# A change to a kernel

A Trainium2 kernel in Tile. Each change is traced through the code before it is run; then its result is given, and at the end why.

## The inputs

From the reference program:

~~~python
kernel_name = 'mk_prb_d1_jaxref_r8_fd708a'
_drawn_inputs = setup_inputs
def setup_inputs(seed: int=0):
    np.random.seed(seed)
    _w = jnp.asarray
    def _L0_attn_setup():
        import jax, jax.numpy as jnp
        import numpy as np
        N_HEADS = 16
        LOCAL_WINDOW = 64
        ROPE_BASE = 10000.0
        def _rotate_half(x):
            x1 = x[..., 0::2]
            x2 = x[..., 1::2]
            return jnp.stack((-x2, x1), axis=-1).reshape(x.shape)
        def _rope_cache(T, hd, dtype):
            half = hd // 2
            inv_freq = 1.0 / ROPE_BASE ** (jnp.arange(half, dtype=dtype) / half)
            t = jnp.arange(T, dtype=dtype)
            freqs = t[:, None] * inv_freq[None, :]
            cos = jnp.repeat(jnp.cos(freqs), 2, axis=-1)
            sin = jnp.repeat(jnp.sin(freqs), 2, axis=-1)
            return (cos, sin)
        key = jax.random.key(seed)
        k1, k2, k3, k4 = jax.random.split(key, 4)
        B, T, C = (2, 256, 128)
        x = jax.random.normal(k1, (B, T, C), dtype=jnp.float32)
        Wqkv = jax.random.normal(k2, (3 * C, C), dtype=jnp.float32) * 0.02
        Wproj = jax.random.normal(k3, (C, C), dtype=jnp.float32) * 0.02
        bproj = jax.random.normal(k4, (C,), dtype=jnp.float32) * 0.02
        return {'x': x, 'Wqkv': Wqkv, 'Wproj': Wproj, 'bproj': bproj}
    _L0_attn_in = _L0_attn_setup()
    def _L0_ffn_setup():
        import jax, jax.numpy as jnp
        import numpy as np
        NUM_EXPERTS = 8
        TOP_K = 2
        D = 128
        H = 4 * D
        B, S = (4, 256)
        key = jax.random.key(seed)
        ks = jax.random.split(key, 8)
        s = 0.02
        return {'x': jax.random.normal(ks[0], (B, S, D), dtype=jnp.float32), 'gate_w': jax.random.normal(ks[1], (NUM_EXPERTS, D), dtype=jnp.float32) * s, 'gate_b': jnp.zeros((NUM_EXPERTS,), dtype=jnp.float32), 'w1': jax.random.normal(ks[2], (NUM_EXPERTS, D, H), dtype=jnp.float32) * s, 'b1': jnp.zeros((NUM_EXPERTS, H), dtype=jnp.float32), 'w2': jax.random.normal(ks[3], (NUM_EXPERTS, H, D), dtype=jnp.float32) * s, 'b2': jnp.zeros((NUM_EXPERTS, D), dtype=jnp.float32)}
    _L0_ffn_in = _L0_ffn_setup()
    _d = {'L0_attn_x': _L0_attn_in['x'], 'L0_attn_Wqkv': _L0_attn_in['Wqkv'], 'L0_attn_Wproj': _L0_attn_in['Wproj'], 'L0_attn_bproj': _L0_attn_in['bproj'], 'L0_ffn_gate_w': _L0_ffn_in['gate_w'], 'L0_ffn_gate_b': _L0_ffn_in['gate_b'], 'L0_ffn_w1': _L0_ffn_in['w1'], 'L0_ffn_b1': _L0_ffn_in['b1'], 'L0_ffn_w2': _L0_ffn_in['w2'], 'L0_ffn_b2': _L0_ffn_in['b2']}
    _x0 = _d['L0_attn_x']
    _d['L0_attn_x'] = jax.random.normal(jax.random.fold_in(jax.random.key(seed), 1), (32, 256, 128), dtype=_x0.dtype)
    del _x0
    return _d
def setup_inputs(seed=0):
    import zlib
    import numpy as np
    out = dict(_drawn_inputs(seed))
    spreads = {'L0_ffn_gate_b': (0.0, 0.1), 'L0_ffn_b1': (0.0, 0.48), 'L0_ffn_b2': (0.0, 0.1)}
    factors = {'L0_attn_Wqkv': 6.39, 'L0_attn_Wproj': 6.27, 'L0_attn_bproj': 2.773}
    for name, (base, spread) in spreads.items():
        noise = np.random.default_rng([zlib.crc32(name.encode()), seed]).standard_normal(out[name].shape)
        drawn = base * np.exp(spread * noise) if base else spread * noise
        out[name] = jnp.asarray(drawn.astype(out[name].dtype))
    for name, factor in factors.items():
        out[name] = (out[name] * factor).astype(out[name].dtype)
    return out
~~~

## The kernel

This version passes the check below. Parts that the changes do not touch are left out, as marked.

~~~python
import math
from contextlib import ExitStack
import numpy as np
import concourse.bass as bass
import concourse.tile as tile
from concourse import mybir
from concourse.masks import make_identity
from concourse._compat import with_exitstack
F32 = mybir.dt.float32
I32 = mybir.dt.int32
BF16 = mybir.dt.bfloat16
AF = mybir.ActivationFunctionType
ALU = mybir.AluOpType
AX = mybir.AxisListType
PSUM = bass.MemoryType.PSUM
P = 128
NH = 16
HD = 8
WIN = 64
T = 256
NE = 8
EPS = 1e-5
ROPE_BASE = 10000.0
NEG = -1.0e30
TB = 512
# ... lines 26 to 31 stand in the diff
C_MK = 256
C_PICK = 448
C_COS = 704
C_SIN = 960
# ... lines 36 to 45 stand in the diff
    c = np.zeros((P, C_ALL), f)
    p = np.arange(P)
    e = np.arange(NE)
    c[:, C_PRE : C_PRE + P] = p[:, None] < p[None, :]
    c[:, C_TIE : C_TIE + NE] = NE - e
# ... lines 51 to 57 stand in the diff
    c[:, C_MQ : C_MQ + 2 * HB] = np.where(ok & (k >= HB), f(0), f(NEG))
    c[:, C_MQ + 2 * HB : C_MQ + 4 * HB] = np.where(ok, f(0), f(NEG))
    q = np.arange(HB)[None, :]
    c[:, C_MK : C_MK + HB] = np.where(q >= r, f(0), f(NEG))
    c[:, C_MK + HB : C_MK + 2 * HB] = np.where(q <= r, f(0), f(NEG))
    c[:, C_MK + 2 * HB : C_MK + 3 * HB] = NEG
    for i in range(4):
        at = C_PICK + HB * i
        c[:HB, at : at + HB] = np.eye(HB, dtype=f)
        c[HB + 3 * i : HB + 3 * i + 3, at : at + HB] = 1
    half = HD // 2
# ... lines 69 to 75 stand in the diff
    ctx: ExitStack,
    tc: tile.TileContext,
    x: bass.AP,
    wqkv: bass.AP,
    wproj: bass.AP,
    bproj: bass.AP,
    gate_w: bass.AP,
    gate_b: bass.AP,
    w1: bass.AP,
    b1: bass.AP,
    w2: bass.AP,
    b2: bass.AP,
    cst: bass.AP,
    zero: bass.AP,
    out: bass.AP,
):
    nc = tc.nc
    B, _, D = x.shape
    H = w1.shape[2]
# ... lines 95 to 100 stand in the diff
    def kept(name, shape, dtype=F32):
        return keep.tile(shape, dtype, tag=name, name=name)
    EN = mybir.EngineType
    ctx.enter_context(
        tc.manual_schedule(engines={EN.PE, EN.DVE, EN.Activation, EN.SP, EN.Pool})
    )
    pools = ExitStack()
    def pool(name, bufs, **kw):
        return pools.enter_context(tc.tile_pool(name=name, bufs=bufs, **kw))
    fixed, work = pool("fixed", 1), pool("work", 2)
    ps_m, ps_s = pool("ps_m", 2, space=PSUM), pool("ps_s", 1, space=PSUM)
    ps_y = pool("ps_y", 2, space=PSUM)
    early = ExitStack()
    xnp = early.enter_context(tc.tile_pool(name="xnp", bufs=1))
    small = early.enter_context(tc.tile_pool(name="small", bufs=2))
    xns = [xnp.tile([P, NT, ROW], F32, tag=f"xn{u}", name=f"xn{u}") for u in range(NU)]
    raw = ExitStack()
    rawp = raw.enter_context(tc.tile_pool(name="raw", bufs=1))
# ... lines 119 to 126 stand in the diff
        nc.sync.dma_start(
            out=xu, in_=xf[u * TB : (u + 1) * TB, :].rearrange("(n p) d -> p n d", p=P)
# ... lines 129 to 160 stand in the diff
        for t in range(3):
            nc.tensor.transpose(pw[:, t * D : (t + 1) * D], wqkv_n[:, t, :], ident)
        nc.vector.tensor_copy(wT[:, 2, :], pw[:, 2 * D : 3 * D])
        for t in range(2):
# ... lines 165 to 187 stand in the diff
    pick_i = kept("pick_i", [NR, 4, HB], BF16)
    own, nxt, non = (slice(C_MK + HB * n, C_MK + HB * (n + 1)) for n in range(3))
    def masks():
        nc.vector.tensor_copy(
            mq, c[:, C_MQ : C_MQ + 4 * HB].rearrange("p (n k) -> p n k", n=2)
        )
        nc.vector.tensor_copy(unit2[0:HB, :], ident[0:HB, 0:HB])
        nc.vector.tensor_copy(unit2[HB:P, :], ident[HB:P, HB:P])
        nc.vector.tensor_copy(unit, ident)
        nc.vector.tensor_copy(
            pick_i, c[0:NR, C_PICK : C_PICK + 4 * HB].rearrange("p (i k) -> p i k", i=4)
        )
    def norm(u, small, misc):
        st = small.tile([P, NT, 6], F32, tag="st", name=f"st{u}")
        mv = small.tile([P, NT, 2], F32, tag="mv", name=f"mv{u}")
# ... lines 203 to 212 stand in the diff
        xn = xns[u]
        for n in range(NT):
            nc.scalar.activation(
# ... lines 216 to 222 stand in the diff
            nc.tensor.transpose(pt[:, n * P : (n + 1) * P], xn[:, n, 0:D], ident)
        nc.scalar.copy(xnT[u], pt)
        yield
        pg = misc(f"pg{u}")
        for n in range(NT):
            nc.tensor.matmul(
                pg[:, n * NE : (n + 1) * NE], lhsT=xnT[u][:, n * P : (n + 1) * P],
                rhs=gwT, start=True, stop=True,
            )
        nc.vector.tensor_add(
            w_all[:, u * NT : (u + 1) * NT, :],
# ... lines 234 to 334 stand in the diff
        at = C_ROW + 64 * k + NT * u
        nc.gpsimd.tensor_copy(xns[u][:, :, D].bitcast(I32), c[:, at : at + NT])
    def spread_tile(n, k):
        spread.append(
            nc.gpsimd.indirect_dma_start(
                out=xs_d,
                out_offset=bass.IndirectOffsetOnAxis(ap=slot[:, n, k : k + 1], axis=0),
                in_=xns[n // NT][:, n % NT, :],
                in_offset=None,
            )
        )
    def apart(transfers, name):
# ... lines 347 to 349 left out
        for t in transfers:
            tc.declare_no_dep(t, group=name, reason="rows of their own")
    class Attention:
        def __init__(self, us, pools):
            self.us = us
# ... lines 355 to 364 stand in the diff
            nc.gpsimd.memset(vst, 1.0)
            self.vsts.append(vst)
            km = fixed.tile([P, 4, HB + T], F32, tag=f"km{n}", name=f"km{n}")
            nc.gpsimd.memset(km, 0.0)
            self.kms.append(km)
            qm = fixed.tile([P, 4, T], F32, tag=f"qm{n}", name=f"qm{n}")
            nc.gpsimd.memset(qm, 0.0)
            self.qms.append(qm)
        def masks(self, n):
            fixed = self.fixed
            pair = []
# ... lines 376 to 382 stand in the diff
                pair.append(rs)
            self.rss.append(pair)
        def misc(self, name, dtype=F32):
            return self.ps_m.tile(
                [P, 2048 // mybir.dt.size(dtype)], dtype, tag="misc", name=name
            )
        def project(self, u, t):
# ... lines 390 to 403 stand in the diff
            a = self.qk[z // 2, t][:, z % 2, :]
            to = (self.qms, self.kms)[t][z % 3]
            at = HB * t
            for s in range(4):
                nc.sync.dma_start(out=to[s::4, s, at : at + T], in_=a[s::4, :])
        def v(self, z):
            u, t0 = z // 2, z % 2 * T
            pv = self.misc(f"pv{z}")
            for n in range(2):
                nc.tensor.matmul(
                    pv[:, n * P : (n + 1) * P],
                    lhsT=xnT[u][:, t0 + n * P : t0 + (n + 1) * P],
                    rhs=wT[:, 2, :], start=True, stop=True,
                )
            for rows, tiles, frm in (
                (slice(0, P), slice(0, 2), slice(0, 2)),
                (slice(0, HB), slice(2, 3), slice(1, 2)),
                (slice(HB, P), slice(2, 3), slice(0, 1)),
            ):
                flat = self.vsts[z % 3][rows, tiles].rearrange("p n i o k -> p (n i o k)")
                step = flat.ap[-1][0]
                n = tiles.stop - tiles.start
                nc.scalar.copy(
                    bass.AP(
                        tensor=flat.tensor, offset=flat.offset,
                        ap=[flat.ap[0], [64 * step, 4 * n], [48 * step, 2], [step, 16]],
                    ),
                    pv[rows, frm.start * P : frm.stop * P].rearrange(
                        "p (i o k) -> p i o k", o=2, k=16
                    ),
                )
        def high(self, z, m, ip):
            q, km = self.qk[z // 2, 0][:, z % 2, :], self.kms[z % 3]
            ps = self.ps_s.tile([P, 2, 4, P], F32, tag="sh", name=f"sh{z}_{m}{ip}")
            def masks():
                for ii in range(2):
                    half = slice(HB * ii, HB * ii + HB)
                    for h in range(2):
                        which = 0 if m == 0 and h == 0 else 1
                        nc.tensor.matmul(
                            ps[HB * h : HB * h + HB, ii, :, :],
                            lhsT=unit2[half, :],
                            rhs=mq[half, which, :].unsqueeze(1).to_broadcast([HB, 4, 2 * HB]),
                            start=True, stop=False, skip_group_check=True,
                        )
# ... lines 449 to 468 left out
            return masks, scores, drain
        def parts(self, z):
            mx = self.seqs[z]["mx"]
            pc = self.work.tile([P, 2, 4, 4, 3], BF16, tag="pc", name=f"pc{z}")
            at = [pc[:, :, :, :, n].rearrange("p m s i -> p m i s") for n in range(3)]
            rest = self.work.tile([P, 2, 4, 4], F32, tag="rest", name=f"rest{z}")
# ... lines 475 to 493 left out
        def less(self, z, n, ip):
            k, qm, rs = self.qk[z // 2, 1][:, z % 2, :], self.qms[z % 3], self.rss[z % 2]
            ps = self.ps_s.tile([P, 2, 4, P], F32, tag="sl", name=f"sl{z}_{n}{ip}")
            def masks():
                for ii in range(2):
                    for e in range(2):
                        nc.tensor.matmul(
                            ps[HB * e : HB * e + HB, ii, :, :],
                            lhsT=pick_i[:, 2 * ip + ii, :],
                            rhs=rs[e][:, :, n * P : (n + 1) * P],
                            start=True, stop=False, skip_group_check=True,
                        )
# ... lines 506 to 518 left out
            def drain():
                pr = self.work.tile([P, 2, 4, P], F32, tag="pr", name=f"pr{z}_{n}{ip}", bufs=3)
                nc.scalar.activation(pr, ps, AF.Exp, scale=1.0 / math.sqrt(HD))
                self.seqs[z]["pr", n, ip] = pr
            return masks, scores, drain
# ... lines 524 to 542 left out
        def divide(self, z):
            flat = self.seqs[z]["yt"].rearrange("p s n k -> p (s n k)")
# ... lines 545 to 562 left out
        def end(self, z):
            u, b, yT = z // 2, z % 2, self.seqs.pop(z)["yT"]
            po = self.misc(f"pj{z}")
            for n in range(2):
                nc.tensor.matmul(
                    po[:, n * D : (n + 1) * D], lhsT=yT[:, n * P : (n + 1) * P], rhs=wpT,
                    start=True, stop=True,
                )
            self.ended.add(z)
            xb = xs[u][:, 2 * b : 2 * b + 2, :]
            nc.vector.tensor_add(xb, po[:, 0 : 2 * D].rearrange("p (n d) -> p n d", d=D), xb)
            self.past.append(xb[0:1, 0, 0:1])
        def run(self, beside):
            us = self.us
            first, stop = 2 * us[0], 2 * us[-1] + 2
            for z in range(first, stop + 4):
                def live(y):
                    return first <= y < stop
                for r in range(4):
                    hi = self.high(z, r // 2, r % 2) if live(z) else None
# ... lines 583 to 589 stand in the diff
                        going = [g for g in going if next(g, going) is not going]
# ... lines 591 to 611 stand in the diff
                        if live(z):
                            self.alone(z, 0)
# ... lines 614 to 639 stand in the diff
            tc.tile_pool(name="hid", bufs=2) as hid,
# ... lines 641 to 650 stand in the diff
                z = wt.tile([P, NHC, D], F32, tag="w2", name=f"w2_{b}")
                nc.sync.dma_start(
# ... lines 653 to 659 stand in the diff
                for n in range(2):
                    nc.tensor.transpose(pt[:, n * P : (n + 1) * P], x[:, n, 0:D], ident)
                xT = io.tile([P, BT], F32, tag="xT", name=f"xgT{b}")
                nc.vector.tensor_copy(xT, pt)
                at = io.tile([P, 2], I32, tag="at", name=f"at{b}", bufs=4)
                nc.vector.tensor_copy(at, x[:, :, D].bitcast(I32))
                return xT, at
            def up(b, xT, a):
                h = hid.tile([P, NHC, BT], F32, tag="h", name=f"h{b}")
                for k, tag in ((0, "sh"), (2, "sl")):
                    ph = ps_s.tile([P, 2, 4, P], F32, tag=tag, name=f"ph{b}_{k}").rearrange(
                        "p o s t -> p (o s t)"
                    )
                    for j in range(2):
                        nc.tensor.matmul(
                            ph[:, j * BT : (j + 1) * BT],
                            lhsT=a[:, (k + j) * P : (k + j + 1) * P], rhs=xT,
                            start=True, stop=True,
                        )
# ... lines 679 to 685 stand in the diff
                po = ps_y.tile([P, 4, P], F32, tag="y", name=f"po{b}").rearrange(
                    "p s t -> p (s t)"
                )[:, 0 : 2 * D].rearrange("p (n d) -> p n d", n=2)
                for n in range(2):
                    for k in range(NHC):
                        nc.tensor.matmul(
                            po[:, n, :], lhsT=h[:, k, n * P : (n + 1) * P], rhs=z[:, k, :],
                            start=(k == 0), stop=(k == NHC - 1),
                        )
                y = io.tile([P, 2, D], F32, tag="y", name=f"yg{b}", bufs=4)
                nc.vector.tensor_add(y, po, bias.unsqueeze(1).to_broadcast([P, 2, D]))
                for n in range(2):
                    returned.append(
                        nc.gpsimd.indirect_dma_start(
                            out=ys_d,
                            out_offset=bass.IndirectOffsetOnAxis(ap=at[:, n : n + 1], axis=0),
                            in_=y[:, n, :],
                            in_offset=None,
                        )
# ... lines 705 to 710 stand in the diff
                now, to = xT, at
                if b + 1 < NB:
                    xT, at = turn(b + 1, ahead[0][0])
                h = up(b, now, a)
                if last is not None:
                    down(*last)
                if b + 4 < NB:
                    ahead.append(load(b + 4))
                last = (b, h, z, bias, to)
            down(*last)
    late = ExitStack()
    def collect(fin):
        def rows(u):
            y = fin.tile([P, 2, NT, D], F32, tag="yc", name=f"yc{u}", bufs=3)
            for k in range(2):
                at = k * B * T + u * TB
# ... lines 727 to 732 left out
        for u in range(NU):
# ... lines 734 to 739 left out
            for j in range(0, NT, 2):
                for i in (j, j + 1):
                    for k in range(2):
                        nc.scalar.mul(y[:, k, i, :], y[:, k, i, :], wts[:, u * NT + i, k : k + 1])
                two = slice(j, j + 2)
                nc.gpsimd.tensor_add(r[:, two, :], y[:, 0, two, :], xs[u][:, two, :])
                nc.gpsimd.tensor_add(r[:, two, :], y[:, 1, two, :], r[:, two, :])
                yield
            nc.sync.dma_start(
# ... lines 749 to 801 stand in the diff
    late.close()
    pools.close()
_INS = [
    "L0_attn_x", "L0_attn_Wqkv", "L0_attn_Wproj", "L0_attn_bproj", "L0_ffn_gate_w",
# ... lines 806 to 808 left out
def kernel(**inputs):
# ... lines 810 to 816 left out
    for name, a in given.items():
        arrays[f"in_{name}_dram"] = a
        args.append(
            nc.dram_tensor(
# ... lines 821 to 823 left out
    for i, (shape, dtype) in enumerate(_OUTS):
        dt = mybir.dt.from_np(np.dtype(dtype))
        args.append(nc.dram_tensor(f"out_{i}_dram", shape, dt, kind="ExternalOutput").ap())
# ... lines 827 to 830 left out
~~~

## The check

Each version is built for the chip and then run in the instruction-level simulator with its race detector on. The run must end, and the outputs must be finite and agree with the reference within bounds. A version can fail by a data race, a semaphore race, a deadlock, NaN or inf, wrong values, a read of memory that it has not written, or a refusal by the build. The simulator fills memory that was never written with NaN and refuses most reads of bytes that still belong to an earlier tile. Tile gives a tile its slot at its first write; tiles of one tag take their slots in the order in which the code first writes them, while other ready work may be reordered; a deadlock over slots is found when the kernel is built.

## Change 1, to the kernel above

~~~diff
--- before.py
+++ after.py
@@ -26,6 +26,8 @@
 NT = TB // P
 BT = 256
 NB = 71
+ER = 8192 + BT
+NG = 4
 HB = 64
 NR = HB + 12
 C_MQ = 0
@@ -36,10 +38,12 @@
 C_PRE = 1216
 C_TIE = 1344
 C_NUM = 1352
-C_BLK = 1360
+C_BASE = 1360
+C_RUN = C_BASE + NE
+C_BLK = C_RUN + 17 * NE
 C_ROW = C_BLK + NB
 C_VOID = C_ROW + 128
-C_ALL = C_VOID + 8
+C_ALL = C_VOID + 30
 ROW = 129
 def constants():
     f = np.float32
@@ -51,7 +55,10 @@
     c[:, C_NUM : C_NUM + NE] = e
     c[:, C_BLK : C_BLK + NB] = np.arange(NB)
     c[:, C_ROW : C_ROW + 128] = p[:, None] + P * np.arange(128)[None, :]
-    c[:, C_VOID : C_VOID + 8] = 2 * 8192 + 8 * p[:, None] + np.arange(8)[None, :]
+    c[:, C_BASE : C_BASE + NE] = ER * e
+    c[:, C_RUN : C_RUN + 17 * NE] = np.arange(17 * NE) % 17 > 0
+    v = np.arange(30)[None, :]
+    c[:, C_VOID : C_VOID + 30] = 2 * 8192 + BT * (v // 2) + 2 * p[:, None] + v % 2
     r = (p % HB)[:, None]
     k = np.arange(2 * HB)[None, :]
     ok = (k >= r) & (k <= r + WIN)
@@ -69,7 +76,7 @@
     inv = f(1.0) / f(ROPE_BASE) ** (np.arange(half, dtype=f) / f(half))
     freq = np.arange(T, dtype=f)[None, :] * inv[p % 32 // 8][:, None]
     c[:, C_COS : C_COS + T] = np.cos(freq)
-    c[:, C_SIN : C_SIN + T] = np.sin(freq)
+    c[:, C_SIN : C_SIN + T] = np.sin(freq) * np.where(p % 8 < 4, f(-1), f(1))[:, None]
     return c, np.zeros((P, 2 * P), f)
 @with_exitstack
 def tile_layer(
@@ -95,6 +102,8 @@
     NHC = H // P
     NU = B * T // TB
     NN = NU * NT
+    GN = NN // NG
+    NI = NB - 2 * B * T // BT
     xf = x.rearrange("b t d -> (b t) d")
     of = out.rearrange("b t d -> (b t) d")
     keep = ctx.enter_context(tc.tile_pool(name="keep", bufs=1))
@@ -119,8 +128,17 @@
     ident = kept("ident", [P, P])
     make_identity(nc, ident)
     c = kept("c", [P, C_ALL])
-    nc.scalar.dma_start(out=c, in_=cst)
     wqkv_n = rawp.tile([P, 3, D], F32, tag="wqkv_n", name="wqkv_n")
+    gw_n = rawp.tile([NE, D], F32, tag="gw_n", name="gw_n")
+    wproj_n = rawp.tile([P, D], F32, tag="wproj_n", name="wproj_n")
+    gb = kept("gb", [P, NE])
+    b1_n = kept("b1_n", [NE, H])
+    b2_n = rawp.tile([NE, D], F32, tag="b2_n", name="b2_n")
+    bp_n = rawp.tile([NE, D], F32, tag="bp_n", name="bp_n")
+    nc.scalar.dma_start(out=gw_n, in_=gate_w)
+    nc.scalar.dma_start(out=gb, in_=gate_b.partition_broadcast(P))
+    nc.scalar.dma_start(out=bp_n, in_=bproj.partition_broadcast(NE))
+    nc.scalar.dma_start(out=b2_n, in_=b2)
     xs = []
     for u in range(NU):
         xu = kept(f"x{u}", [P, NT, D])
@@ -129,32 +147,29 @@
         )
         if u == 0:
             nc.sync.dma_start(out=wqkv_n, in_=wqkv.rearrange("(t p) c -> p t c", p=P))
+            nc.sync.dma_start(out=c, in_=cst)
+        if u == 1:
+            nc.sync.dma_start(out=wproj_n, in_=wproj)
+            nc.sync.dma_start(out=b1_n, in_=b1)
         xs.append(xu)
-    gw_n = rawp.tile([NE, D], F32, tag="gw_n", name="gw_n")
-    nc.scalar.dma_start(out=gw_n, in_=gate_w)
-    gb = kept("gb", [P, NE])
-    nc.scalar.dma_start(out=gb, in_=gate_b.partition_broadcast(P))
-    bproj_b = kept("bproj_b", [P, D])
-    nc.scalar.dma_start(out=bproj_b, in_=bproj.partition_broadcast(P))
-    wproj_n = rawp.tile([P, D], F32, tag="wproj_n", name="wproj_n")
-    nc.scalar.dma_start(out=wproj_n, in_=wproj)
-    b1_n = rawp.tile([NE * NHC, P], F32, tag="b1_n", name="b1_n")
-    nc.scalar.dma_start(out=b1_n, in_=b1.rearrange("e (c p) -> (e c) p", p=P))
-    xs_d = tc.dram_tile([(NB + 1) * BT, ROW], F32, name="xs_d")
-    ys_d = tc.dram_tile([2 * B * T + (NB + 1) * BT, D], F32, name="ys_d")
+    xs_d = tc.dram_tile([NE * ER + NI * BT, ROW], F32, name="xs_d")
+    ys_d = tc.dram_tile([2 * B * T + (NE + NI) * BT, D], F32, name="ys_d")
+    b2_d = tc.dram_tile([NE, D], F32, name="b2_d")
     cos = c[:, C_COS : C_COS + T].unsqueeze(1).to_broadcast([P, 2, T])
     sin = c[:, C_SIN : C_SIN + T].unsqueeze(1).to_broadcast([P, 2, T])
     wT = kept("wT", [P, 3, D])
-    wrT = kept("wrT", [P, 2, D])
     gwT = kept("gwT", [P, NE])
     wpT = kept("wpT", [P, D])
-    b1T = kept("b1T", [P, NE * NHC])
     nhalf = kept("nhalf", [P, NT])
     w_all = kept("w_all", [P, NN, NE])
     wts = kept("wts", [P, NN, 2])
+    top = kept("top", [P, 2, NN])
     slot = kept("slot", [P, NN, 2], I32)
-    exps = kept("exps", [1, NB], I32)
-    b1_b = kept("b1_b", [P, NB, NHC])
+    run = kept("run", [P, NE, GN + 1])
+    ends = kept("ends", [1, NE], I32)
+    exps = kept("exps", [1, 2, NB], I32)
+    b1_b = kept("b1_b", [P, NHC, NB])
+    ones = kept("ones", [P, P])
     xnT = [kept(f"xnT{u}", [P, TB]) for u in range(NU)]
     def weights(misc):
         pw = misc("pw")
@@ -165,23 +180,18 @@
             natural = pw[:, t * D : (t + 1) * D].rearrange(
                 "p (i s d) -> p i d s", i=4, s=4
             )
-            pairs = wT[:, t, :].rearrange("p (i m two s) -> p i m two s", i=4, m=4, two=2)
-            rpairs = wrT[:, t, :].rearrange("p (i m two s) -> p i m two s", i=4, m=4, two=2)
             nc.vector.tensor_copy(
                 wT[:, t, :].rearrange("p (i d s) -> p i d s", i=4, d=HD), natural
             )
-            nc.vector.tensor_scalar_mul(rpairs[:, :, :, 0, :], pairs[:, :, :, 1, :], -1.0)
-            nc.vector.tensor_copy(rpairs[:, :, :, 1, :], pairs[:, :, :, 0, :])
         pw2 = misc("pw2")
         nc.tensor.matmul(pw2[:, 0:NE], lhsT=gw_n, rhs=ident[0:NE, 0:NE], start=True, stop=True)
         nc.vector.tensor_copy(gwT, pw2[:, 0:NE])
+    def weights_late(misc):
         pw3 = misc("pw3")
         nc.tensor.transpose(pw3[:, 0:D], wproj_n, ident)
         nc.vector.tensor_copy(wpT, pw3[:, 0:D])
-        pw4 = misc("pw4")
-        n1 = NE * NHC
-        nc.tensor.matmul(pw4[:, 0:n1], lhsT=b1_n, rhs=ident[0:n1, 0:n1], start=True, stop=True)
-        nc.vector.tensor_copy(b1T, pw4[:, 0:n1])
+        nc.vector.tensor_add(b2_n, b2_n, bp_n)
+        nc.sync.dma_start(out=b2_d[:, :], in_=b2_n)
     mq = kept("mq", [P, 2, 2 * HB], BF16)
     unit = kept("unit", [P, P], BF16)
     unit2 = kept("unit2", [P, HB], BF16)
@@ -203,10 +213,12 @@
         for n in range(NT):
             nc.vector.bn_stats(st[:, n, :], xs[u][:, n, :])
             nc.vector.bn_aggr(mv[:, n, :], st[:, n, :])
+            if n == 1:
+                yield
         ve = small.tile([P, NT], F32, tag="ve", name=f"ve{u}")
         nc.vector.tensor_scalar_add(ve, mv[:, :, 1], EPS)
         rstd = small.tile([P, NT], F32, tag="rstd", name=f"rstd{u}")
-        nc.gpsimd.tensor_tensor(rstd, ve, nhalf, ALU.pow)
+        att.then(lambda: nc.gpsimd.tensor_tensor(rstd, ve, nhalf, ALU.pow))
         yield
         off = small.tile([P, NT], F32, tag="off", name=f"off{u}")
         nc.vector.scalar_tensor_tensor(off, mv[:, :, 0], -1.0, rstd, ALU.mult, ALU.mult)
@@ -216,7 +228,6 @@
                 xn[:, n, 0:D], xs[u][:, n, :], AF.Identity,
                 bias=off[:, n : n + 1], scale=rstd[:, n : n + 1],
             )
-        nc.gpsimd.tensor_add(xs[u], xs[u], bproj_b.unsqueeze(1).to_broadcast([P, NT, D]))
         yield
         pt = misc(f"pt{u}")
         for n in range(NT):
@@ -234,101 +245,126 @@
             pg[:, 0 : NT * NE].rearrange("p (n e) -> p n e", e=NE),
             gb.unsqueeze(1).to_broadcast([P, NT, NE]),
         )
-    def route(rt, misc):
+    def route(g, rt, misc):
+        tiles = slice(g * GN, (g + 1) * GN)
+        def temp(name, shape, dtype=F32):
+            return rt.tile(shape, dtype, tag=name, name=f"{name}_{g}")
+        def wide(a):
+            return a.unsqueeze(2).to_broadcast([P, GN, NE])
+        def highest(w, k):
+            m = top[:, k, tiles]
+            nc.vector.tensor_reduce(m, w, AX.X, ALU.max)
+            oh = temp(f"oh{k}", [P, GN, NE])
+            nc.vector.tensor_tensor(oh, w, wide(m), ALU.is_equal)
+            nc.vector.tensor_mul(
+                oh, oh, c[:, C_TIE : C_TIE + NE].unsqueeze(1).to_broadcast([P, GN, NE])
+            )
+            yield
+            t = temp("t", [P, GN])
+            nc.vector.tensor_reduce(t, oh, AX.X, ALU.max)
+            nc.vector.tensor_tensor(oh, oh, wide(t), ALU.is_equal)
+            return oh
+        w = w_all[:, tiles, :]
+        oh0 = yield from highest(w, 0)
+        rest = temp("rest", [P, GN, NE])
+        nc.vector.scalar_tensor_tensor(rest, oh0, NEG, w, ALU.mult, ALU.add)
+        yield
+        oh1 = yield from highest(rest, 1)
+        both = temp("both", [P, GN, NE])
+        nc.vector.tensor_add(both, oh0, oh1)
+        flat = both.rearrange("p n e -> p (n e)")
+        n = GN * NE
+        pre = misc(f"pre{g}")
+        nc.tensor.matmul(
+            pre[:, 0:n], lhsT=c[:, C_PRE : C_PRE + P], rhs=flat, start=True, stop=True
+        )
+        nc.tensor.matmul(pre[:, n : 2 * n], lhsT=ones, rhs=flat, start=True, stop=True)
+        row = temp("row", [P, GN, NE])
+        nc.scalar.copy(row, pre[:, 0:n].rearrange("p (n e) -> p n e", e=NE))
+        tot = temp("tot", [P, NE, GN + 1])
+        nc.scalar.copy(
+            tot[:, :, 1:], pre[:, n : 2 * n].rearrange("p (n e) -> p e n", e=NE)
+        )
+        nc.scalar.copy(
+            tot[:, :, 0], run[:, :, GN] if g else c[:, C_BASE : C_BASE + NE]
+        )
+        yield
+        nc.vector.tensor_tensor_scan(
+            run.rearrange("p e n -> p (e n)"), c[:, C_RUN : C_RUN + NE * (GN + 1)],
+            tot.rearrange("p e n -> p (e n)"), 0.0, ALU.mult, ALU.add,
+        )
+        nc.vector.tensor_add(row, row, run[:, :, 0:GN].rearrange("p e n -> p n e"))
+        for k, oh in enumerate((oh0, oh1)):
+            if k:
+                yield
+            nc.vector.tensor_mul(oh, oh, row)
+            with nc.allow_low_precision(reason="whole numbers"):
+                nc.vector.tensor_reduce(slot[:, tiles, k], oh, AX.X, ALU.add)
+    def blocks(rt, misc):
         def temp(name, shape, dtype=F32):
             return rt.tile(shape, dtype, tag=name, name=name)
-        def wide(a):
-            return a.unsqueeze(2).to_broadcast([P, NN, NE])
-        def col(at, n=NE):
-            return c[:, at : at + n].unsqueeze(1).to_broadcast([P, NN, n])
-        def highest(w, name):
-            m = temp(f"m{name}", [P, NN])
-            nc.vector.tensor_reduce(m, w, AX.X, ALU.max)
-            oh = temp(f"oh{name}", [P, NN, NE])
-            nc.vector.tensor_tensor(oh, w, wide(m), ALU.is_equal)
-            yield
-            nc.vector.tensor_mul(oh, oh, col(C_TIE))
-            t = temp("t", [P, NN])
-            nc.vector.tensor_reduce(t, oh, AX.X, ALU.max)
-            yield
-            nc.vector.tensor_tensor(oh, oh, wide(t), ALU.is_equal)
-            return m, oh
-        m0, oh0 = yield from highest(w_all, "0")
-        rest = temp("rest", [P, NN, NE])
-        nc.vector.scalar_tensor_tensor(rest, oh0, NEG, w_all, ALU.mult, ALU.add)
-        m1, oh1 = yield from highest(rest, "1")
-        ex = m1
-        nc.vector.tensor_sub(ex, m1, m0)
+        after, base = run[:, :, GN], c[:, C_BASE : C_BASE + NE]
+        nc.vector.tensor_copy(ends, after[0:1, :])
+        nb_i = temp("nb_i", [P, NE], I32)
+        nc.vector.scalar_tensor_tensor(nb_i, after, float(BT - 1), base, ALU.add, ALU.subtract)
+        nc.vector.tensor_single_scalar(
+            nb_i, nb_i, BT.bit_length() - 1, ALU.arith_shift_right
+        )
+        nb = temp("nb", [P, NE])
+        nc.vector.tensor_copy(nb, nb_i)
+        f = temp("f", [P, 3, NE])
+        nc.vector.tensor_tensor_scan(f[:, 1, :], ones[:, 0:NE], nb, 0.0, ALU.mult, ALU.add)
+        nc.vector.tensor_sub(f[:, 0, :], f[:, 1, :], nb)
+        yield
+        idle = NE * ER - (NB - NI) * BT
+        nc.vector.scalar_tensor_tensor(
+            f[:, 2, :], f[:, 0, :], -float(BT), base, ALU.mult, ALU.add
+        )
+        nc.vector.tensor_scalar_add(f[:, 2, :], f[:, 2, :], -float(idle))
+        pf = misc("pf")
+        for k in range(3):
+            nc.tensor.matmul(
+                pf[0:NE, k : k + 1], lhsT=f[:, k, :], rhs=ident[:, 0:1], start=True, stop=True
+            )
+        nc.tensor.matmul(
+            pf[0:NE, 3:4], lhsT=c[:, C_NUM : C_NUM + NE], rhs=ident[:, 0:1], start=True, stop=True
+        )
+        fT = temp("fT", [NE, 4])
+        nc.vector.tensor_copy(fT, pf[0:NE, 0:4])
+        blk = c[0:NE, C_BLK : C_BLK + NB]
+        oh = temp("ohb", [NE, NB])
+        nc.vector.tensor_scalar(oh, blk, fT[:, 0:1], None, ALU.is_ge)
+        nc.vector.scalar_tensor_tensor(oh, blk, fT[:, 1:2], oh, ALU.is_lt, ALU.mult)
+        yield
+        pn = misc("pn")
+        for k in range(2):
+            nc.tensor.matmul(
+                pn[0:1, k * NB : (k + 1) * NB], lhsT=fT[:, 3 - k : 4 - k], rhs=oh,
+                start=True, stop=True,
+            )
+        nums = temp("nums", [1, 2, NB])
+        nc.scalar.copy(nums.rearrange("p k b -> p (k b)"), pn[0:1, 0 : 2 * NB])
+        pb = misc("pb")
+        for k in range(NHC):
+            nc.tensor.matmul(
+                pb[:, k * NB : (k + 1) * NB], lhsT=b1_n[:, k * P : (k + 1) * P], rhs=oh,
+                start=True, stop=True,
+            )
+        nc.scalar.copy(b1_b.rearrange("p k b -> p (k b)"), pb[:, 0 : NHC * NB])
+        yield
+        nc.vector.tensor_copy(exps[:, 0, :], nums[:, 0, :])
+        at = temp("at", [1, NB])
+        nc.vector.tensor_scalar(
+            at, c[0:1, C_BLK : C_BLK + NB], float(BT), float(idle), ALU.mult, ALU.add
+        )
+        nc.vector.tensor_add(exps[:, 1, :], at, nums[:, 1, :])
+        ex, den = temp("ex", [P, NN]), temp("den", [P, NN])
+        nc.vector.tensor_sub(ex, top[:, 1, :], top[:, 0, :])
         nc.scalar.activation(ex, ex, AF.Exp)
-        den = temp("t", [P, NN])
+        yield
         nc.vector.tensor_scalar_add(den, ex, 1.0)
         nc.vector.reciprocal(wts[:, :, 0], den)
         nc.vector.tensor_mul(wts[:, :, 1], wts[:, :, 0], ex)
-        yield
-        both = temp("both", [P, NN, NE])
-        nc.vector.tensor_add(both, oh0, oh1)
-        ones = temp("ones", [P, P])
-        nc.gpsimd.memset(ones, 1.0)
-        flat = both.rearrange("p n e -> p (n e)")
-        pre = misc("pre")
-        nc.tensor.matmul(pre, lhsT=c[:, C_PRE : C_PRE + P], rhs=flat, start=True, stop=True)
-        tot = misc("tot")
-        nc.tensor.matmul(tot, lhsT=ones, rhs=flat, start=True, stop=True)
-        row = temp("rest", [P, NN, NE])
-        nc.scalar.copy(row.rearrange("p n e -> p (n e)"), pre)
-        nc.scalar.copy(flat, tot)
-        tot = both
-        incl = temp("incl", [P, NN, NE])
-        for e in range(NE):
-            if e % 4 == 0:
-                yield
-            nc.vector.tensor_tensor_scan(
-                incl[:, :, e], ones[:, 0:NN], tot[:, :, e], 0.0, ALU.mult, ALU.add
-            )
-        yield
-        count = incl[:, NN - 1, :]
-        nb_i = temp("nb_i", [P, NE], I32)
-        nc.vector.tensor_scalar_add(nb_i, count, float(BT - 1))
-        nc.vector.tensor_single_scalar(
-            nb_i, nb_i, BT.bit_length() - 1, ALU.arith_shift_right
-        )
-        nb = temp("nb", [P, NE])
-        nc.vector.tensor_copy(nb, nb_i)
-        upto = temp("upto", [P, NE])
-        nc.vector.tensor_tensor_scan(upto, ones[:, 0:NE], nb, 0.0, ALU.mult, ALU.add)
-        first = temp("first", [P, NE])
-        nc.vector.tensor_sub(first, upto, nb)
-        yield
-        nc.vector.tensor_add(row, incl, row)
-        nc.vector.tensor_sub(row, row, tot)
-        nc.vector.scalar_tensor_tensor(
-            row, first.unsqueeze(1).to_broadcast([P, NN, NE]), float(BT), row, ALU.mult, ALU.add
-        )
-        at = temp("at", [P, NN, 2])
-        for k, oh in enumerate((oh0, oh1)):
-            yield
-            nc.vector.tensor_mul(oh, oh, row)
-            nc.vector.tensor_reduce(at[:, :, k], oh, AX.X, ALU.add)
-        nc.vector.tensor_copy(slot, at)
-        def blocks(a):
-            return a.unsqueeze(1).to_broadcast([P, NB, NE])
-        blk = c[:, C_BLK : C_BLK + NB].unsqueeze(2).to_broadcast([P, NB, NE])
-        yield
-        ohb = temp("ohb", [P, NB, NE])
-        past = temp("past", [P, NB, NE])
-        nc.vector.tensor_tensor(ohb, blk, blocks(first), ALU.is_ge)
-        nc.vector.tensor_tensor(past, blk, blocks(upto), ALU.is_lt)
-        nc.vector.tensor_mul(ohb, ohb, past)
-        yield
-        num = temp("num", [P, NB])
-        nc.vector.tensor_mul(past, ohb, blocks(c[:, C_NUM : C_NUM + NE]))
-        nc.vector.tensor_reduce(num, past, AX.X, ALU.add)
-        nc.vector.tensor_copy(exps, num[0:1, :])
-        b1e = b1T.rearrange("p (o e k) -> p o k e", o=1, e=NE)
-        for k in range(NHC):
-            yield
-            nc.vector.tensor_mul(past, ohb, b1e[:, :, k, :].to_broadcast([P, NB, NE]))
-            nc.vector.tensor_reduce(b1_b[:, :, k], past, AX.X, ALU.add)
     spread, returned = [], []
     gap = kept("gap", [1, 1])
     def numbers(u, k):
@@ -355,10 +391,17 @@
             self.work, self.ps_m, self.ps_y, self.ps_s, fixed = pools
             self.fixed = fixed
             self.vsts, self.kms, self.qms, self.rss = [], [], [], []
-            self.qk = {}
+            self.qk, self.half = {}, {}
             self.seqs = {}
             self.ended = set()
+            self.later = []
             self.past = []
+        def then(self, work):
+            self.later.append(work)
+        def flush(self):
+            for work in self.later:
+                work()
+            self.later.clear()
         def clear(self, n):
             fixed = self.fixed
             vst = fixed.tile([P, 3, 4, 2, 32], F32, tag=f"vst{n}", name=f"vst{n}")
@@ -376,7 +419,7 @@
             for o, kinds in enumerate(((own, nxt, own, nxt), (non, own, nxt, own))):
                 rs = fixed.tile([NR, 4, T], BF16, tag=f"rs{n}{o}", name=f"rs{n}{o}")
                 for j, kind in enumerate(kinds):
-                    nc.vector.tensor_copy(
+                    nc.scalar.copy(
                         rs[0:HB, :, j * HB : (j + 1) * HB],
                         c[0:HB, kind].unsqueeze(1).to_broadcast([HB, 4, HB]),
                     )
@@ -390,14 +433,18 @@
             name = "qk"[t]
             a = self.misc(f"p{name}{u}")
             nc.tensor.matmul(a, lhsT=wT[:, t, :], rhs=xnT[u], start=True, stop=True)
-            b = self.misc(f"pr{name}{u}")
-            nc.tensor.matmul(b, lhsT=wrT[:, t, :], rhs=xnT[u], start=True, stop=True)
+            rb = self.work.tile([P, 2, T], F32, tag="rot", name=f"rot{name}{u}")
+            nc.vector.stream_shuffle(
+                rb.rearrange("p b t -> p (b t)"), a, [n ^ 4 for n in range(32)]
+            )
+            self.then(lambda: nc.gpsimd.tensor_mul(rb, rb, sin))
             ra = self.work.tile(
                 [P, 2, T], F32, tag=f"{name}T", name=f"{name}T{u}", bufs=2 + t
             )
             nc.vector.tensor_mul(ra, a.rearrange("p (b t) -> p b t", t=T), cos)
-            rb = self.work.tile([P, 2, T], F32, tag="rot", name=f"rot{name}{u}")
-            nc.vector.tensor_mul(rb, b.rearrange("p (b t) -> p b t", t=T), sin)
+            self.half[u, t] = ra, rb
+        def sum(self, u, t):
+            ra, rb = self.half.pop((u, t))
             nc.vector.tensor_add(ra, ra, rb)
             self.qk[u, t] = ra
         def alone(self, z, t):
@@ -583,7 +630,7 @@
                     lz, ln = (z - 2, 1) if r < 2 else (z - 1, 0)
                     lo = self.less(lz, ln, 1 - r % 2) if live(lz) else None
                     both = [w for w in (hi, lo) if w is not None]
-                    for w in both:
+                    for w in reversed(both):
                         w[0]()
                     going = [w[1]() for w in both]
                     while going:
@@ -591,21 +638,29 @@
                     for w in both:
                         w[2]()
                     u = z // 2 + 1
+                    more = live(z) and u in us
                     if r == 0:
+                        if z % 2 and more:
+                            self.sum(u, 0)
                         if live(z - 2):
                             self.values(z - 2, 0)
                         if live(z - 1):
                             self.parts_rows(z - 1)
                     if r == 1:
-                        if live(z):
-                            self.v(z)
+                        if z % 2:
+                            if live(z):
+                                self.v(z)
+                            if more:
+                                self.sum(u, 1)
+                        elif more and z:
+                            self.project(u, 0)
                         if live(z - 3):
                             self.end(z - 3)
-                        if z % 2 == 1 and live(z) and u in us:
-                            self.project(u, 0)
                         if live(z) and live(z + 1):
                             self.alone(z + 1, 1)
                     if r == 2:
+                        if z == 0:
+                            self.project(u, 0)
                         if live(z - 2):
                             self.values(z - 2, 1)
                             self.divide(z - 2)
@@ -614,26 +669,42 @@
                     if r == 3:
                         if live(z):
                             self.parts(z)
-                        if z % 2 == 0 and live(z) and u in us:
-                            self.project(u, 1)
+                        if z % 2 == 0:
+                            if more:
+                                self.project(u, 1)
+                            if live(z):
+                                self.v(z)
                     next(beside, None)
+                    self.flush()
                     self.past.clear()
             for _ in beside:
                 pass
     att = Attention(list(range(NU)), (work, ps_m, ps_y, ps_s, fixed))
     misc = att.misc
     nc.gpsimd.memset(nhalf, -0.5)
-    att.clear(0)
+    for n in range(3):
+        att.clear(n)
+    nc.gpsimd.memset(ones, 1.0)
     for n, _ in enumerate(norm(0, small, misc)):
-        if n == 0:
+        att.flush()
+        if n == 1:
             weights(misc)
-    att.project(0, 1)
-    att.alone(0, 1)
-    att.project(0, 0)
-    masks()
-    att.clear(1)
-    att.clear(2)
+        if n == 2:
+            masks()
+        if n == 3:
+            for t in (1, 0):
+                att.project(0, t)
+                att.flush()
+                if t == 0:
+                    att.sum(0, 1)
+                    att.alone(0, 1)
+            att.sum(0, 0)
+    weights_late(misc)
     raw.close()
+    second = norm(1, small, misc)
+    for _ in range(2):
+        next(second)
+    att.flush()
     def experts():
         with (
             tc.tile_pool(name="wt", bufs=5) as wt,
@@ -641,10 +712,13 @@
             tc.tile_pool(name="io", bufs=2) as io,
         ):
             def load(b):
-                e = nc.sync.value_load(exps[0:1, b : b + 1], min_val=0, max_val=NE - 1)
+                e = nc.sync.value_load(exps[0:1, 0, b : b + 1], min_val=0, max_val=NE - 1)
+                r = nc.sync.value_load(
+                    exps[0:1, 1, b : b + 1], min_val=0, max_val=NE * ER + (NI - 1) * BT
+                )
                 x = wt.tile([P, 2, ROW], F32, tag="xg", name=f"xg{b}")
                 nc.sync.dma_start(
-                    out=x, in_=xs_d[b * BT : (b + 1) * BT, :].rearrange("(p n) d -> p n d", n=2)
+                    out=x, in_=xs_d[bass.ds(r, BT), :].rearrange("(p n) d -> p n d", n=2)
                 )
                 a = wt.tile([P, H], F32, tag="w1", name=f"w1_{b}")
                 nc.sync.dma_start(out=a, in_=w1[bass.ds(e, 1), :, :].rearrange("o d h -> (o d) h"))
@@ -653,7 +727,7 @@
                     out=z, in_=w2[bass.ds(e, 1), :, :].rearrange("o (k p) d -> p (o k) d", p=P)
                 )
                 bias = wt.tile([P, D], F32, tag="b2", name=f"b2_{b}")
-                nc.sync.dma_start(out=bias, in_=b2[bass.ds(e, 1), :].to_broadcast([P, D]))
+                nc.sync.dma_start(out=bias, in_=b2_d[bass.ds(e, 1), :].to_broadcast([P, D]))
                 return x, a, z, bias
             def turn(b, x):
                 pt = misc(f"pxg{b}")[:, 0:BT]
@@ -679,7 +753,7 @@
                     for j in range(2):
                         nc.scalar.activation(
                             h[:, k + j, :], ph[:, j * BT : (j + 1) * BT], AF.Gelu,
-                            bias=b1_b[:, b, k + j : k + j + 1],
+                            bias=b1_b[:, k + j, b : b + 1],
                         )
                 return h
             def down(b, h, z, bias, at):
@@ -705,6 +779,8 @@
                     )
                     nc.gpsimd.memset(gap, 0.0)
             ahead = [load(b) for b in range(4)]
+            yield
+            yield
             (xT, at), last = turn(0, ahead[0][0]), None
             for b in range(NB):
                 x, a, z, bias = ahead.pop(0)
@@ -749,53 +825,84 @@
                 out=of[u * TB : (u + 1) * TB, :].rearrange("(n p) d -> p n d", p=P), in_=r
             )
     def beside():
-        filled = early.enter_context(ExitStack())
-        pool = filled.enter_context(tc.tile_pool(name="void", bufs=1))
-        voids = [pool.tile([P, 8, ROW], F32, tag=f"void{n}", name=f"void{n}") for n in range(2)]
-        for void in voids:
-            nc.gpsimd.memset(void, 0.0)
+        rt = early.enter_context(tc.tile_pool(name="rt", bufs=1))
+        void = rt.tile([P, NE, 2, ROW], F32, tag="void", name="void")
+        nc.gpsimd.memset(void, 0.0)
+        def fill(first, n):
+            at = C_VOID + 2 * first
+            nc.gpsimd.tensor_copy(
+                void[:, 0:n, :, D].bitcast(I32),
+                c[:, at : at + 2 * n].rearrange("p (n k) -> p n k", k=2),
+            )
+        due = {u: u - 1 if u < 4 else 6 + 15 * (u - 4) // 4 for u in range(1, NU)}
+        done, slots = [0], []
+        def norms():
+            going = []
+            for now in range(NN * 4):
+                if now in (2, 5):
+                    att.masks(now // 5)
+                for u in [u for u, at in due.items() if at == now]:
+                    numbers(u, 0)
+                    going.append((u, second if u == 1 else norm(u, small, misc)))
+                    if 1 < u < 4:
+                        next(going[-1][1])
+                still = []
+                for u, g in going:
+                    if next(g, g) is g:
+                        done.append(u)
+                    else:
+                        still.append((u, g))
+                going = still
+                yield
+                if len(done) == NU:
+                    return
+        def routes():
+            for g in range(NG):
+                while not all(u in done for u in range(NU // NG * g, NU // NG * (g + 1))):
+                    yield
+                yield from route(g, rt, misc)
+                slots.append(g)
+                yield
+            yield from blocks(rt, misc)
+        def scatters():
+            for g in range(NG):
+                while g not in slots:
+                    yield
+                for n in range(2 * GN):
+                    k, tile_ = n // GN, g * GN + n % GN
+                    if k and n % NT == 0:
+                        numbers(tile_ // NT, 1)
+                    nc.gpsimd.tensor_copy(gap, att.past[0] if n % 2 == 0 else att.past[-1])
+                    spread_tile(tile_, k)
+                    if n % 2:
+                        yield
         numbers(0, 0)
-        going = []
-        rows = 0
-        for u in range(1, NU):
-            going.append(norm(u, small, misc))
-            going = [g for g in going if next(g, going) is not going]
-            numbers(u, 0)
-            if u == 3:
-                att.masks(0)
-            if u == 6:
-                att.masks(1)
-            for _ in range(2):
-                if u > 1 and rows < (NB + 1) * BT:
-                    void = voids[rows // (8 * P) % 2]
-                    nc.gpsimd.tensor_scalar_add(
-                        void[:, :, D].bitcast(I32), c[:, C_VOID : C_VOID + 8], float(rows)
-                    )
-                    nc.sync.dma_start(
-                        out=xs_d[rows : rows + 8 * P, :].rearrange("(p n) d -> p (n d)", n=8),
-                        in_=void.rearrange("p n d -> p (n d)"),
-                    )
-                    rows += 8 * P
+        rows = NE * ER
+        fill(NE, NI)
+        spread.append(
+            nc.sync.dma_start(
+                out=xs_d[rows : rows + NI * BT, :].rearrange("(j p n) d -> p j n d", p=P, n=2),
+                in_=void[:, 0:NI],
+            )
+        )
+        lanes = [scatters(), norms(), routes()]
+        while lanes:
+            lanes = [lane for lane in lanes if next(lane, lane) is not lane]
             yield
-        assert rows == (NB + 1) * BT
-        filled.close()
-        rt = early.enter_context(tc.tile_pool(name="rt", bufs=1))
-        while going:
-            going = [g for g in going if next(g, going) is not going]
-            yield
-        for n, _ in enumerate(route(rt, misc)):
-            if n % 2:
-                yield
-        for n in range(2 * NN):
-            if n >= NN and n % NT == 0:
-                numbers(n // NT - NU, 1)
-            nc.gpsimd.tensor_copy(gap, att.past[0] if n % 2 == 0 else att.past[-1])
-            spread_tile(n % NN, n // NN)
-            if n % 2:
-                yield
+        fill(0, NE)
+        for e in range(NE):
+            end = nc.sync.value_load(
+                ends[0:1, e : e + 1], min_val=ER * e, max_val=ER * (e + 1) - BT
+            )
+            spread.append(
+                nc.sync.dma_start(
+                    out=xs_d[bass.ds(end, BT), :].rearrange("(p n) d -> p n d", n=2),
+                    in_=void[:, e],
+                )
+            )
         apart(spread, "spread")
         early.close()
-        experts()
+        yield from experts()
         apart(returned, "returned")
         yield from collect(late.enter_context(tc.tile_pool(name="fin", bufs=1)))
     att.run(beside())
~~~

### Trace

1. Hunks in order.
   - Constants: `ER`=8448 and `NG`=4. `C_BASE`, `C_RUN` and a wider `C_VOID` enter `c`, and the sine table gets a sign.
   - Loads: `bproj_b`, `wrT` and `b1T` go. `b1_n`, `ones`, `top`, `run` and `ends` are kept, and `b2_d` is a new DRAM tile.
   - `xs_d` has 8·8448+7·256=69376 rows, `ys_d` 16384+15·256=20224.
   - `norm` defers its Pool `pow`; the bias add moves into `b2_d`.
   - `route` runs per group of 16 tiles; `blocks` makes the block tables.
   - `project` uses `stream_shuffle`, a deferred Pool multiply and `sum`.
   - `run` moves `project` and `v`, reverses the masks and flushes.
   - `experts` loads at a register row and yields twice; `beside` becomes three lanes.

2. Rotation. `wT` columns are `(i d s)` with d=8 and s=4, so partition = 32i+4d+s. The old code paired d with d^1, which is partition ^4. `[n ^ 4 for n in range(32)]` is its own inverse, so direction does not matter, and it stays inside 32 partitions. Old values were −a[odd] for even d and +a[even] for odd d; `p % 8 < 4` marks even d with −1. The source is PSUM fp32; the Trainium skill's VectorE page lists a 1× rate for STREAM_SHUFFLE from PSUM. The multiply on Pool touches only `rb` and `sin`, both in SBUF.

3. Can a deferred write be traced after its reader? `pow` is queued in `norm`'s second segment and `off` reads `rstd` in the third. The prelude flushes at every yield of norm 0. For u=1, two `next` calls are followed by `att.flush()`. For u=2 and 3 both first segments run in one tick, then `run` flushes. Later norms advance one segment per tick. `rb`: project(1,0) at z=0 r=2 and project(1,1) at r=3 are flushed in those ticks; the sums come at z=1 r=0 and r=1, before `alone(2, 1)`. Project(2,0) is at z=2 r=1 and its sum at z=3 r=0. Two `rot` slots hold exactly the two live halves.

4. Is `xnT[u]` written before `project`? With tick = 4z+r, u=1 does its third segment at tick 0 and the fourth (the copy) at tick 1; project(1,0) precedes `next(beside)` in tick 2. u=4 is due at 6, copied at 9 and projected at 25. u=15 is due at 47, copied at 50 and projected at 113.
   - Reused slots: the `small` tiles of u=3 begin at tick 2, after u=1's last reads at tick 0. q(u) takes q(u−2)'s slot at z=2u−2, after its last use at 2u−3.
   - `v(z)` rewrites `vsts[z%3]` at z, after `values(z-3,1)` at z−1 r=2.
   - `att.masks` at ticks 2 and 5 precedes `parts_rows` at ticks 4 and 8.

5. Route arithmetic. `C_RUN` is 0 at every 17th entry, so the scan restarts at `tot[:,:,0]`: `C_BASE` for g=0, later the previous `run[:,:,16]`, copied before `run` is overwritten. `run[e,n]` is base plus the counts of earlier tiles; `row` adds the rank from `pre`. Largest values stay below 67584, exact in fp32. The integer reduction sits under `allow_low_precision`. `pre` fills 256 of 512 columns and is drained within the segment.

6. Blocks. `idle`=67584−64·256=51200. A used block gives 256·blk+51200+(base−256·first−51200), which is base+256(blk−first). An idle block has an all-zero `oh`: blk=64 gives 67584 and blk=70 gives 69120, the declared maximum. Since Σceil(count/256) ≤ 71 and ≥ 64, idle blocks number at most 7. `fT` column 3 is the expert number, column 2 the row term, and `3 - k` selects them in that order. `pb` uses 284 columns; `b1_n` [8,128] with `oh` [8,71] gives [128,71].

7. Are all rows of `xs_d` that get read written? Scatters cover [base,end). The end fill writes end to end+255, past the last partial block, and end ≤ base+8192 stays in the region. Idle rows are filled at the first tick with numbers 16384+256·(8+j). Experts' fills use j=0..7, so returned rows never repeat and end at 20223. `fill(0, NE)` overwrites `void` after the idle DMA reads it, a tracked overlap on a tile. `apart` removes order only among disjoint writes; the register-row loads still overlap every writer. Body lines of `apart` are left out.

8. Bias. `b2_n` receives `bp_n` and goes to `b2_d`. Each token sums two expert outputs with weights 1/(1+ex) and ex/(1+ex), total 1, so `bproj` enters once. The load of `b2_d` follows its write as a tracked DRAM tile.

9. Could PSUM slots lock when `experts` emits all blocks in one tick? `ps_y` has two slots, and `yt` is live from r=0 until `divide` at r=2. Group 3's norms end at tick 51 and its slots at 56. Scatters take ticks 11–26, 27–42, 43–58 and 59–74 and end at 75, which still yields. Loads come at 76, the second yield at 77, and blocks at 78 = 4·19+2, right after `divide(17)`. So `yt` has been consumed in trace order. `sh` and `sl` are drained in their tick, and z=19 has no pending half.

10. `att.past[0]` at tick 11 must exist. The visible append is in `end` only; the other appends are in omitted lines. Tick 11 is z=2 r=3, with high, less and `parts` all live as in later turns, and from tick 13 `end` runs too. Nothing printed differs from the later turns used before.

11. Space, keep, tile sizes before padding: +664 `c`, +2048 `b1_n`, +512 `ones`, +512 `top`, +544 `run`, +32 `ends`, +284 `exps`, −512 `bproj_b`, −1024 `wrT`, −128 `b1T` = +2932 bytes. The `rt` pool falls from about 16990 to 13250 bytes with `void` inside, so the early peak shrinks. `raw` stays at 3584. PSUM tags are unchanged at eight banks.

12. Scatter order. `numbers(tile_ // NT, 1)` rewrites column D on Pool after that unit's first scatters; the overlap with their source reads is on a tile and tracked. `C_ROW` is unchanged.

13. Weighing. The riskiest new access is the unordered group of fills and scatters in `xs_d`, closed by the disjoint ranges in `ends` and `C_BASE`. Next is the experts' use of `ps_y`. No fault was reached in the printed lines; leftover doubt rests in the omitted bodies and the builder's checks. The forecast is a pass.

Verdict before the run: it passes the check (chance of passing: 80 in 100).

### Result

The version passed the check. It also gave the right result on a Trainium2 chip.

## Why change 1 passed

A near version deadlocked:

~~~text
DeadlockException: Deadlock detected!
Tile pb_3697 (needed by I-3703, InstMatmult from kernel.py::349) is waiting for a slot of tag 'misc' of pool 'ps_m' (bufs=2); all of that tag's slots are held by pf_3645, pk8_3685.
If the tiles on a line above must be live at the same time, raise bufs= for their tag or give some of them another tag.
  line 938, in kernel: with _tile.TileContext(nc) as tc:
~~~

From that version to this one (the hunks that bear on the fault; 6 others are left out):

~~~diff
--- before.py
+++ after.py
@@ -329,6 +327,9 @@
                 pf[0:NE, k : k + 1], lhsT=f[:, k, :], rhs=ident[:, 0:1], start=True, stop=True
             )
+        nc.tensor.matmul(
+            pf[0:NE, 3:4], lhsT=c[:, C_NUM : C_NUM + NE], rhs=ident[:, 0:1], start=True, stop=True
+        )
         fT = temp("fT", [NE, 4])
-        nc.vector.tensor_copy(fT[:, 0:3], pf[0:NE, 0:3])
+        nc.vector.tensor_copy(fT, pf[0:NE, 0:4])
         blk = c[0:NE, C_BLK : C_BLK + NB]
         oh = temp("ohb", [NE, NB])
@@ -336,14 +337,13 @@
         nc.vector.scalar_tensor_tensor(oh, blk, fT[:, 1:2], oh, ALU.is_lt, ALU.mult)
         yield
+        pn = misc("pn")
+        for k in range(2):
+            nc.tensor.matmul(
+                pn[0:1, k * NB : (k + 1) * NB], lhsT=fT[:, 3 - k : 4 - k], rhs=oh,
+                start=True, stop=True,
+            )
+        nums = temp("nums", [1, 2, NB])
+        nc.scalar.copy(nums.rearrange("p k b -> p (k b)"), pn[0:1, 0 : 2 * NB])
         pb = misc("pb")
-        num = temp("num", [NE, 1])
-        nc.tensor.matmul(
-            pf[0:NE, 4:5], lhsT=c[:, C_NUM : C_NUM + NE], rhs=ident[:, 0:1], start=True, stop=True
-        )
-        nc.vector.tensor_copy(num, pf[0:NE, 4:5])
-        for k, a in enumerate((num, fT[:, 2:3])):
-            nc.tensor.matmul(
-                pf[0:1, 8 + k * NB : 8 + (k + 1) * NB], lhsT=a, rhs=oh, start=True, stop=True
-            )
         for k in range(NHC):
             nc.tensor.matmul(
@@ -353,10 +353,10 @@
         nc.scalar.copy(b1_b.rearrange("p k b -> p (k b)"), pb[:, 0 : NHC * NB])
         yield
-        nc.vector.tensor_copy(exps[:, 0, :], pf[0:1, 8 : 8 + NB])
+        nc.vector.tensor_copy(exps[:, 0, :], nums[:, 0, :])
         at = temp("at", [1, NB])
         nc.vector.tensor_scalar(
             at, c[0:1, C_BLK : C_BLK + NB], float(BT), float(idle), ALU.mult, ALU.add
         )
-        nc.vector.tensor_add(exps[:, 1, :], at, pf[0:1, 8 + NB : 8 + 2 * NB])
+        nc.vector.tensor_add(exps[:, 1, :], at, nums[:, 1, :])
         ex, den = temp("ex", [P, NN]), temp("den", [P, NN])
         nc.vector.tensor_sub(ex, top[:, 1, :], top[:, 0, :])
@@ -439,8 +439,4 @@
             )
             self.then(lambda: nc.gpsimd.tensor_mul(rb, rb, sin))
-            self.half[u, t] = a, rb
-        def turn(self, u, t):
-            name = "qk"[t]
-            a, rb = self.half[u, t]
             ra = self.work.tile(
                 [P, 2, T], F32, tag=f"{name}T", name=f"{name}T{u}", bufs=2 + t
@@ -647,5 +643,4 @@
                         if z % 2 and more:
                             self.sum(u, 0)
-                            self.turn(u, 1)
                         if live(z - 2):
                             self.values(z - 2, 0)
@@ -678,8 +671,8 @@
                             self.parts(z)
                         if z % 2 == 0:
-                            if live(z - 3):
-                                self.end(z - 3)
                             if more:
                                 self.project(u, 1)
+                            if live(z):
+                                self.v(z)
                     next(beside, None)
                     self.flush()
~~~

The spot that the message names is the two-slot `misc` tag of `ps_m` in the third segment of `blocks`. By count that is tick 59, z=14 and r=3, where `self.project(u, 1)` for u=8 has just run.

In the passing version `pf` is finished by `nc.vector.tensor_copy(fT, pf[0:NE, 0:4])` a segment earlier. `nums` takes `pn` out before `pb` is written. `project` reads `a` to the end itself, with `tensor_mul(ra, a..., cos)`. So no `misc` tile outlives its tick there.

The near version kept both slots. `exps` was copied from `pf` one yield after `pb`, and `self.half[u, t] = a, rb` left the last read of `pk8` to `self.turn(u, 1)` at z=15, r=0. The message says the same: `pb_3697` waits while `pf_3645` and `pk8_3685` hold all slots. Both releasing reads are traced after `pb`'s matmuls. Likely the Vector queue reaches them only behind work such as the drain of `high`, which needs the blocked tensor queue; that drain's body is left out, and the printed drain of `less` runs on ScalarE.

The rule comes from the message and the check's text: slots go in first-write order, and a cycle is refused at build.

The trace in hindsight. The forecast was right, but no step counted the `misc` slots of `blocks` against `project`. Step 9 asks about a slot lock for `ps_y`, `sh` and `sl` but not for `misc`; its tick counts are right. Step 11 is false in "`raw` stays at 3584": the printed tiles were 1536+512+512+512 = 3072 bytes and become 3584. The +2932 total recounts correctly. Step 12's "`C_ROW` is unchanged" holds for the table's contents only: its offset moves from 1431 to 1575. Step 10 rested on left-out appends to `past`, and step 7 on the left-out part of `apart`; the pass settles both for the check, and the right result on the chip agrees with it.

To carry over. When work is split across yields that interleave with another emitter, list every PSUM tile of a shared tag whose last read comes after a yield. Compare that count, at each tick, with the tag's `bufs` before the next tile is first written.
